# A change to a kernel

A Trainium2 kernel in Tile for eight cores. Each change is traced through the code before it is run; then its result is given, and at the end why.

## The inputs

From the reference program:

~~~python
kernel_name = 'mk_audio_tower_d1_tok_audfeat512_r4_853c15'
~~~

The reference program's inputs, by name, type and shape, before any split over the cores:

~~~text
x: bfloat16 [8, 64, 1000]
L0_tok_W1: bfloat16 [202, 808]
L0_tok_b1: bfloat16 [808]
L0_tok_W2: bfloat16 [808, 128]
L0_tok_b2: bfloat16 [128]
L0_attn_A: bfloat16 [32, 32]
L0_attn_B: bfloat16 [32, 128]
L0_attn_C: bfloat16 [128, 32]
L0_attn_D: bfloat16 [128]
L0_attn_log_dt: bfloat16 [128]
L0_attn_W_out: bfloat16 [128, 128]
L0_attn_b_out: bfloat16 [128]
L0_ffn_Wuz: bfloat16 [256, 128]
L0_ffn_buz: bfloat16 [256]
L0_ffn_Wwz: bfloat16 [256, 256]
L0_ffn_bwz: bfloat16 [256]
L0_ffn_Wur: bfloat16 [256, 128]
L0_ffn_bur: bfloat16 [256]
L0_ffn_Wwr: bfloat16 [256, 256]
L0_ffn_bwr: bfloat16 [256]
L0_ffn_Wu: bfloat16 [256, 128]
L0_ffn_bu: bfloat16 [256]
L0_ffn_Ww: bfloat16 [256, 256]
L0_ffn_bw: bfloat16 [256]
L0_ffn_Wo: bfloat16 [128, 256]
L0_ffn_bo: bfloat16 [128]
~~~

## The kernel

This version passes the check below. Parts that the changes do not touch are left out, as marked.

~~~python
import numpy as np
import ml_dtypes
import concourse.bass as bass
import concourse.tile as tile
from concourse import mybir
from concourse.masks import make_identity
DT = mybir.dt
AF = mybir.ActivationFunctionType
OP = mybir.AluOpType
ET = mybir.EngineType
F32, F16, BF = DT.float32, DT.float16, DT.bfloat16
L = 320
CHUNKS = [(0, 8), (8, 12), (12, 18), (18, 28), (28, 48), (48, 88), (88, 128), (128, 192), (192, 256), (256, 320)]
PARTS = [(0, 64), (64, 128), (128, 256), (256, 320)]
NDBL = 11
PI = float(np.pi)
def _mu(n, a=3e-6):
    out = []
    for _ in range(n):
        out.append(2 / (1 + a))
        r = (1 - a) / (1 + a)
        a = 1 - r * r
    return out
def input_shard_spec():
    return {"x": (("core_a", "core_b", "hbm"), None, None)}
# ... lines 26 to 28 left out
    ph = 2 * np.pi * ((n * k) % 200) / 200
# ... lines 30 to 40 left out
def kernel(tc, ins, outs):
    nc = tc.nc
    from contextlib import ExitStack
    with ExitStack() as es:
        sb = es.enter_context(tc.sbuf_pool(name="sb", bufs=1))
        def T(shape, dt, name):
            return sb.tile(shape, dt, name=name)
        mm = nc.tensor.matmul
        V, A_, G = nc.vector, nc.scalar, nc.gpsimd
# ... lines 50 to 60 left out
        w2 = T([101, 8, 128], BF, "w2")
# ... lines 62 to 68 left out
        boP = T([128, 128], BF, "boP")
        ab16, an16 = T([102, L], F16, "ab16"), T([101, L], F16, "an16")
        ones = T([128, 128], BF, "ones")
# ... lines 72 to 75 left out
        idt, id16, id32 = T([128, 128], BF, "idt"), T([128, 128], F16, "id16"), T([32, 32], F32, "id32")
# ... lines 77 to 113 left out
        U = pk.tile([128, 512], F32, name="U")
        X = pk.tile([128, 512], F32, name="X")
        pro = ExitStack()
        pp = pro.enter_context(tc.psum_pool(name="pp", bufs=1))
        pR, pP, pRE, pIM, pH0, pH1 = [pp.tile([128, 512], F32, name="q" + n) for n in ("R", "P", "RE", "IM", "H0", "H1")]
        PB, gates = {}, []
        def swap():
            pro.close()
            ps = es.enter_context(tc.psum_pool(name="ps", bufs=1))
            for k in "rcz":
                b = ps.tile([128, 2, 512], F32, name="g" + k)
                gates.append(b)
                PB[k] = (b[:, 0, :], b[:, 1, :])
        plan = []
        def op(eng, dur, fn, r, w, pr, rel=0.0):
            plan.append((eng, dur, fn, tuple(r.split()), tuple(w.split()), pr, rel))
        e, dts, mh = T([128, 128], F32, "e"), T([128, 1], F32, "dts"), T([128, 1], F32, "mh")
# ... lines 131 to 141 left out
        AX = mybir.AxisListType.X
        V.memset(AbT[:], 0.0)
        V.memset(BbT[:], 0.0)
        def vop(dur, fn, r, w, pr=0, rel=0.0):
            op("DVE", dur, fn, r, w, pr, rel)
        def pop(dur, fn, r, w, pr=0, rel=0.0):
            op("PE", dur, fn, r, w, pr, rel)
        def aop(dur, fn, r, w, pr=0, rel=0.0):
            op("ACT", dur, fn, r, w, pr, rel)
        def gop(dur, fn, r, w, pr=0, rel=0.0):
            op("POOL", dur, fn, r, w, pr, rel)
# ... lines 153 to 163 left out
        bx = X[:, 0:16].bitcast(F16)
        vop(0.085, lambda: V.tensor_scalar(I2[:], id32[:], 2.0, None, op0=OP.mult), "id32", "I2", 3)
        for k in range(1, NDBL + 1):
            gop(0.1, lambda k=k: G.tensor_scalar(cI[:, k, :], id32[:], float(1 - mu[k]), None, op0=OP.mult), "id32", f"cI{k}", 3, 10.6)
        vop(0.146, lambda: V.tensor_scalar(Mq[:], M[:], Dr[:, 0:1], None, op0=OP.mult), "M Dr", "Mq")
        vop(0.1, lambda: V.transpose(MqT[:], Mq[:]), "Mq", "MqT")
        pop(0.107, lambda: mm(qR, MqT[:], MqT[:], start=True, stop=True), "MqT", "qR")
        vop(0.1, lambda: V.scalar_tensor_tensor(Rm[0][:], qR, -mu[0] / 32, id32[:], op0=OP.mult, op1=OP.add), "qR id32", "R0")
        vop(0.1, lambda: V.tensor_tensor(Pm[0][:], Rm[0][:], id32[:], op=OP.add), "R0 id32", "P0")
        def upd(k):
            b = (k + 1) % 3
            pop(0.107, lambda: mm(qP, Rm[b][:], Pm[k % 2][:], start=True, stop=True), f"R{b} P{k % 2}", "qP")
            vop(0.102, lambda: V.tensor_tensor(Pm[1 - k % 2][:], qP, Pm[k % 2][:], op=OP.add), f"qP P{k % 2}", f"P{1 - k % 2}")
        def dbl(k):
            a, b = k % 3, (k + 1) % 3
            pop(0.107, lambda: mm(qR, Rm[a][:], Rm[a][:], start=True, stop=True), f"R{a}", "qR")
            if k > 0:
                upd(k - 1)
            vop(0.102, lambda: V.scalar_tensor_tensor(Rm[b][:], qR, mu[k + 1], cI[:, k + 1, :], op0=OP.mult, op1=OP.add), f"qR cI{k + 1}", f"R{b}")
        for k in range(NDBL):
            dbl(k)
        upd(NDBL - 1)
        P = Pm[NDBL % 2]
        pn = f"P{NDBL % 2}"
        pB = pR[:, 64:96]
        pop(0.107, lambda: mm(qR, Mq[:], P[:], start=True, stop=True), "Mq " + pn, "qR")
        pop(0.107, lambda: mm(qP, P[:], Mq[:], start=True, stop=True), "Mq " + pn, "qP")
        vop(0.098, lambda: V.tensor_scalar(Xm[:], qR, gain, None, op0=OP.mult), "qR", "Xm")
        vop(0.098, lambda: V.tensor_scalar(XT[:], qP, gain, None, op0=OP.mult), "qP", "XT")
        pop(0.107, lambda: mm(qR, MqT[:], Xm[:], start=True, stop=True), "MqT Xm", "qR")
        vop(0.102, lambda: V.tensor_tensor(Zm[:], I2[:], qR, op=OP.subtract), "I2 qR", "Zm")
        pop(0.107, lambda: mm(qP, Zm[:], XT[:], start=True, stop=True), "Zm XT", "qP")
        vop(0.098, lambda: V.tensor_copy(iT16[:, 0:32], qP), "qP", "iT")
        vop(0.158, lambda: V.scalar_tensor_tensor(AbT[:32, 0:32], qP, Dr2[:, 0:1], id32[:], op0=OP.mult, op1=OP.subtract), "qP Dr2 id32", "AbT")
        pop(0.107, lambda: mm(pR[:, 64:96], bs16[:], iT16[:, 0:32], start=True, stop=True), "bs iT", "qR", 3)
        vop(0.1, lambda: V.tensor_copy(BbT[:, 0:32], pR[:, 64:96]), "qR", "BbT", 3)
        xT = T([128, 2, 384], BF, "xT")
        xb = X[:, :].bitcast(BF)
        ub = U[:, :].bitcast(BF)
        g16 = T([101, 8, L], F16, "g16")
        h = T([128, 3, 128], F32, "h")
        hb2 = T([128, 3, 128], F32, "hb2")
        x1 = T([128, 3, 128], F16, "x1")
        x1T = T([128, 384], F16, "x1T")
        def layernorm(dst, src, nm, eng=None):
            n = src.shape[0]
            p0 = src.base_partition() if callable(src.base_partition) else src.base_partition
            st = T([128, 6], F32, "st" + nm)
            ag = T([128, 2], F32, "ag" + nm)
            rs = T([128, 1], F32, "rs" + nm)
            ve = T([128, 1], F32, "ve" + nm)
            sl = slice(p0, p0 + n)
            ops = [
                lambda: V.bn_stats(st[sl, :], src),
                lambda: V.bn_aggr(ag[sl, :], st[sl, :]),
                lambda: V.tensor_scalar(ve[sl, :], ag[sl, 1:2], 1e-5, None, op0=OP.add),
                lambda: G.tensor_tensor(rs[sl, :], ve[sl, :], nhalf[sl, :], op=OP.pow),
                lambda: (eng or V).tensor_scalar(dst, src, ag[sl, 0:1], rs[sl, 0:1], op0=OP.subtract, op1=OP.mult),
            ]
            return ops
        slices = ((0, 64), (64, L))
        f = {}
# ... lines 226 to 228 left out
        class Tok:
            def __init__(self, q):
                self.q = q
                self.a, self.b = slices[q]
                self.pr = (1, 2)[q]
                self.n = self.b - self.a
                self.RE, self.IM = ((pRE, pIM), (pH0, pH1))[q][0][:101, 0:self.n], ((pRE, pIM), (pH0, pH1))[q][1][:101, 0:self.n]
            def F(self, nm):
                return f[nm, self.q][:]
            def N(self, names):
                if self.q:
                    names = names.replace("pRE", "pH0").replace("pIM", "pH1")
                return " ".join(x if x in ("pRE", "pIM", "pH0", "pH1", "X", "tbl") else f"{x}.{self.q}" for x in names.split())
            def go(self, kind, dur, fn, r, w, rel=0.0, pr=None):
                op(kind, dur, fn, self.N(r), self.N(w), self.pr if pr is None else max(pr, 0), rel)
            def front(self):
                q, a, b, F, RE, IM, go = self.q, self.a, self.b, self.F, self.RE, self.IM, self.go
                n = self.n
                bk, bn, js = ((xb, "X", ((0, 0, 128),)), (ub, "U", ((0, 0, 128), (1, 128, 96), (2, 224, 96))))[q]
                def tr():
                    for j, o, g in js:
                        for kh in range(2):
                            nc.tensor.transpose(bk[:, kh * 320 + o:kh * 320 + o + g], x_sb[:g, j, kh * 128:kh * 128 + 128], idb[:g, :g])
                def dftmm(dst, i, c):
                    kh, j = c // 2, c % 2
                    mm(dst, dft[:, kh, j, i, :], xT[:, kh, a:b], start=(c == 0), stop=(c == 3))
# ... lines 255 to 263 left out
                go("DVE", 0.065 + self.n / 960, lambda: V.tensor_tensor(F("s"), F("re2"), F("im2"), op=OP.add), "re2 im2", "s")
                go("ACT", d, lambda: A_.activation(F("xa"), RE, AF.Abs), "pRE", "xa")
            def root(self):
                F, go = self.F, self.go
                d, dv = 0.095 + self.n / 1200, 0.065 + self.n / 960
                go("ACT", d, lambda: A_.activation(F("ls"), F("s"), AF.Ln, bias=tiny[:101, 0:1]), "s tbl", "ls")
                go("ACT", d - 0.045, lambda: A_.activation(F("r"), F("ls"), AF.Exp, scale=0.5), "ls tbl", "r")
                go("DVE", dv, lambda: V.tensor_tensor(F("den"), F("r"), F("xa"), op=OP.add), "r xa", "den")
                go("ACT", d - 0.045, lambda: A_.activation(F("ls"), F("den"), AF.Ln), "den tbl", "ls")
                go("ACT", d - 0.045, lambda: A_.activation(F("rec"), F("ls"), AF.Exp, scale=-1.0), "ls tbl", "rec")
            def mid(self):
                q, a, b, F, RE, IM, go = self.q, self.a, self.b, self.F, self.RE, self.IM, self.go
                d, dv, dp = 0.145 + self.n / 1200, 0.065 + self.n / 960, (0.23, 0.71)[q]
                go("ACT", d, lambda: A_.activation(F("sx"), RE, AF.Sign, bias=tiny[:101, 0:1]), "pRE", "sx", pr=1 + 2 * q)
                go("DVE", dv, lambda: V.tensor_tensor(F("iq"), IM, F("sx"), op=OP.mult), "pIM sx", "iq", pr=1 + 2 * q)
                go("DVE", dv, lambda: V.tensor_tensor(F("w"), F("iq"), F("rec"), op=OP.mult), "iq rec", "w")
                go("ACT", d, lambda: A_.activation(F("sy"), IM, AF.Sign, bias=tiny[:101, 0:1]), "pIM", "sy", pr=1 + 2 * q)
                go("POOL", dp, lambda: G.tensor_tensor(F("m"), F("sy"), F("sx"), op=OP.mult), "sx sy", "m", pr=1 + 2 * q)
                go("POOL", dp, lambda: G.tensor_tensor(F("q0"), F("sy"), F("m"), op=OP.subtract), "sy m", "q0", pr=1 + 2 * q)
                go("ACT", d - 0.05, lambda: A_.activation(ab16[0:101, a:b], F("r"), AF.Copy, scale=1.0 / 32), "r", "ab16", pr=1 + 2 * q)
            def arc(self):
                a, b, F, go = self.a, self.b, self.F, self.go
                d, dv = 0.095 + self.n / 1200, 0.065 + self.n / 960
                go("ACT", d, lambda: A_.activation(F("at"), F("w"), AF.Arctan), "w tbl", "at", pr=3 * self.q)
                go("DVE", dv, lambda: V.scalar_tensor_tensor(an16[:, a:b], F("q0"), PI / 4, F("at"), op0=OP.mult, op1=OP.add), "q0 at", "an16", pr=3 * self.q)
            def w1(self):
                a, b = self.a, self.b
                for m in range(8):
                    bi = m % 4
                    bn = ("pRE", "pIM", "U", "X")[bi]
                    pm = (pRE, pIM, U, X)[bi][:101, 0:b - a]
                    er = T([101, b - a], F32, f"er{m}")
                    op("PE", self.n * 2 / 1200, lambda m=m, pm=pm: w1mm(m, a, b, pm), "ab16.0 an16.0 w1b", bn, 1)
                    op("ACT", 0.05 + self.n / 1200, lambda pm=pm, er=er: w1erf(er[:], pm), bn + " tbl", f"er{m}", 1)
                    op("DVE", 0.065 + self.n / 960, lambda m=m, pm=pm, er=er: w1g(m, a, b, er[:], pm), f"er{m} {bn}", f"g{m}", 1)
        def w1mm(m, a, b, pm, parts=(0, 1)):
            if 0 in parts:
                mm(pm, w1a[:, m * 101:(m + 1) * 101], ab16[:, a:b], start=True, stop=False)
            if 1 in parts:
                mm(pm, w1b[:, m * 101:(m + 1) * 101], an16[:, a:b], start=False, stop=True)
        def w1erf(er, pm):
            A_.activation(er, pm, AF.Erf, scale=float(32 / np.sqrt(2)))
        def w1g(m, a, b, er, pm):
            V.scalar_tensor_tensor(g16[:, m, a:b], er, 1.0, pm, op0=OP.add, op1=OP.mult)
        class Part:
            def __init__(self, i):
                self.a, self.b = PARTS[i]
                self.j = self.a // 128
                self.o = self.j * 128
                self.p0, self.p1 = self.a - self.o, self.b - self.o
                self.sl = slice(self.p0, self.p1)
                self.ln = layernorm(x1[self.sl, self.j, :], h[self.sl, self.j, :], f"a{i}")
            def w2mm(self, ph, m):
                mm(ph[:self.p1, :], g16[:, m, self.o:self.b], w2[:, m, :], start=(m == 0), stop=(m == 7))
            def hop(self, ph):
                V.scalar_tensor_tensor(h[self.sl, self.j, :], ph[self.sl, :], 16.0, b2bc[self.sl, :], op0=OP.mult, op1=OP.add)
            def hbop(self):
                G.tensor_tensor(hb2[self.sl, self.j, :], h[self.sl, self.j, :], bobc[self.sl, :], op=OP.add)
            def tr(self, tb):
                mm(tb, x1[:self.p1, self.j, :], id16[:self.p1, self.sl], start=True, stop=True)
            def cp(self, tb):
                A_.activation(x1T[:, self.a:self.b], tb, AF.Copy)
            def uB(self):
                mm(U[:, self.a:self.b], BbT[:], x1T[:, self.a:self.b], start=False, stop=True, skip_group_check=True)
            def hb_mm(self, ps=X):
                mm(ps[:self.p1, 384:512], x1T[:, self.o:self.b], WDT[:], start=True, stop=True)
            def hb_add(self, ps=X):
                V.tensor_tensor(hb2[self.sl, self.j, :], ps[self.sl, 384:512], hb2[self.sl, self.j, :], op=OP.add)
        parts = [Part(i) for i in range(4)]
        def w2ln():
            p = parts[0]
            ph, tb = pRE[:, 384:512], U[:, 448:512]
            for m in range(8):
                op("PE", 0.107, lambda m=m: p.w2mm(ph, m), f"g{m} pRE", "pRE", 1, 17.0)
            op("DVE", 0.202, lambda: p.hop(ph), "pRE", "h0", 1)
            op("DVE", 0.202, p.ln[0], "h0", "st0", 1)
            op("POOL", 0.383, p.hbop, "h0", "hb0", 2)
            op("DVE", 0.075, p.ln[1], "st0", "ag0", 1)
            op("DVE", 0.069, p.ln[2], "ag0", "ve0", 1)
            op("POOL", 0.505, p.ln[3], "ve0", "rs0", 1)
            op("DVE", 0.256, p.ln[4], "rs0 ag0 h0", "x10", 1)
            op("PE", 0.107, lambda: p.tr(tb), "x10 id16", "U", 1)
            op("ACT", 0.105, lambda: p.cp(tb), "U", "xt0", 1)
        W = {k: T([128, 2, 256], BF, "W" + k) for k in "rzc"}
        UW = T([128, 3, 256], BF, "UW")
        WoT, wtT = T([128, 2, 128], BF, "WoT"), T([128, 128], BF, "wtT")
        WDT, WCT = T([128, 128], F16, "WDT"), T([128, 128], F16, "WCT")
        V.memset(WCT[:], 0.0)
        d32 = T([128, 1], F32, "d32")
        def wprep(k, rel):
            for ih in range(2):
                for oh in range(2):
                    op("PE", 0.107, lambda ih=ih, oh=oh: nc.tensor.transpose(xb[:, ih * 256 + oh * 128:ih * 256 + oh * 128 + 128], wn[k][:, oh, ih * 128:(ih + 1) * 128], idb), "", "X", 3, rel)
            for ih in range(2):
                op("ACT", 0.264, lambda ih=ih: A_.activation(W[k][:, ih, :], xb[:, ih * 256:(ih + 1) * 256], AF.Copy), "X", f"W{k}{ih}", 3)
        def uprep(rel):
            for i, k in enumerate("rzc"):
                for oh in range(2):
                    op("PE", 0.107, lambda i=i, k=k, oh=oh: nc.tensor.transpose(xb[:, i * 256 + oh * 128:i * 256 + oh * 128 + 128], un[k][:, oh, :], idb), "", "X", 3, rel)
            for i in range(3):
                op("ACT", 0.264, lambda i=i: A_.activation(UW[:, i, :], xb[:, i * 256:(i + 1) * 256], AF.Copy), "X", f"UW{i}", 3)
        def oprep(rel):
            for kh in range(2):
                op("PE", 0.107, lambda kh=kh: nc.tensor.transpose(xb[:, kh * 128:kh * 128 + 128], won[:, kh * 128:(kh + 1) * 128], idb), "", "X", 3, rel)
            op("PE", 0.107, lambda: nc.tensor.transpose(xb[:, 256:384], wout[:], idb), "", "X", 3, rel)
            op("ACT", 0.158, lambda: A_.activation(wtT[:], xb[:, 256:384], AF.Copy), "X", "wtT", 3)
            op("ACT", 0.264, lambda: A_.activation(WoT[:].rearrange("p a b -> p (a b)"), xb[:, 0:256], AF.Copy), "X", "WoT", 3)
            op("POOL", 0.124, lambda: G.tensor_copy(d32[:], d_bf[:]), "", "d32", 3, rel)
            op("PE", 0.107, lambda: mm(X[:32, 256:384], c_bf[:], wtT[:], start=True, stop=True), "wtT", "X", 3)
            op("POOL", 0.574, lambda: G.tensor_scalar(WDT[:], wtT[:], d32[:, 0:1], None, op0=OP.mult), "wtT d32", "WDT", 3)
            op("DVE", 0.198, lambda: V.tensor_copy(WCT[:32, :], X[:32, 256:384]), "X", "WCT", 3)
        t0, t1 = Tok(0), Tok(1)
# ... lines 376 to 402 left out
        def emit_plan():
# ... lines 404 to 406 left out
            for i, (eng, dur, fn, r, w, pr, rel) in enumerate(plan):
# ... lines 408 to 410 left out
                for x in w:
                    if x in lw:
                        deps[i].add((lw[x], 0))
                    for k in rd.get(x, ()):
                        if k != i:
                            deps[i].add((k, 0))
                for x in r:
                    rd.setdefault(x, []).append(i)
                for x in w:
                    lw[x] = i
                    rd[x] = []
            lat = {"PE": 0.197, "ACT": 0.165, "DVE": 0.145, "POOL": 0.2}
            end, free, order = {}, dict.fromkeys(lat, 0.0), []
            todo, last = list(range(n)), False
            while todo:
                cand = []
                for i in todo:
                    if all(d in end for d, _ in deps[i]):
                        eng, dur, fn, r, w, pr, rel = plan[i]
                        t = max([rel, free[eng]] + [end[d] + (0.0 if plan[d][0] == eng and (eng == "PE" or not raw) else lat[plan[d][0]] + (0.1 if pr else 0.0)) for d, raw in deps[i]])
                        cand.append((t, pr, i))
                t0, p0, i0 = min(cand)
                best = min((p, t, i) for t, p, i in cand if t <= t0 + 0.03 and plan[i][0] == plan[i0][0])
                p, t, i = best
                for t2, p2, i2 in cand:
                    if plan[i2][0] == plan[i][0] and p2 < p and p2 <= 1 and t2 < t + plan[i][1] - (0.1 if p2 == 0 else 0.2):
                        p, t, i = p2, t2, i2
                eng, dur = plan[i][0], plan[i][1]
                if eng == "PE":
                    small = plan[i][4][0] in ("qR", "qP")
                    dur += 0.109 * (small != last)
                    last = small
                end[i] = free[eng] = t + dur
                order.append((t, len(order), i))
                todo.remove(i)
            for t, _, i in sorted(order):
                plan[i][2]()
        S = T([128, 384], F16, "S")
        zero = lambda x, d, w="": gop(d, lambda: G.memset(x, 0.0), "", w, 5, 15.0)
        zero(S[:], 0.35, "S")
        hist = T([128, L + 1, 4], F32, "hist")
        V.memset(hist[:, 0, :], 0.0)
        hv = lambda t: hist[:, t, :].rearrange("p (m i) -> p m i", i=2)[:, :, 1]
        hs16 = T([128, 2, 384], F16, "hs16")
        zero(hs16[:], 0.67)
        WS = T([128, 2, 256], F16, "WS")
        two = lambda n, dt: [T([128, 2], dt, n + str(i)) for i in range(2)]
        z, rh = two("z", F32), two("rh", F16)
        four = lambda n: [T([128, 2, 2], F32, n + str(i)) for i in range(2)]
        om, cv = four("om"), four("cv")
        for t in om:
            zero(t[:], 0.03)
        flat = lambda x: x[:].rearrange("p m i -> p (m i)")
        c16 = two("c16", F16)
        vp = [T([128, 2, 2], F16, f"vp{i}") for i in range(2)]
        h1 = T([128, 3, 128], F32, "h1")
        x2 = [T([128, 128], F16, f"x2_{i}") for i in range(2)]
        for t in x2:
            zero(t[:], 0.135)
        x2T = [T([128, 64], F16, f"x2T_{i}") for i in range(2)]
        o32 = T([128, 128], F32, "o32")
        mine = [T([128, 256], BF, "mine0"), T([64, 128], BF, "mine1")]
        every = [T([128, 8, 256], BF, "every0"), T([64, 8, 128], BF, "every1")]
        out = outs[0]
        started = set()
        def wmm(bank, col, w, kh, m, rhs):
            mm(bank[m][:, col:col + 1], w[:, kh, m * 128:(m + 1) * 128], rhs, start=False, stop=True, skip_group_check=True)
        def ssm_mm(k):
            if 0 < k < L:
                mm(U[:, k:k + 1], AbT[:], S[:, k - 1:k], start=False, stop=True, skip_group_check=True)
        def ssm_act(k):
            if k < L:
                A_.activation(S[:, k:k + 1], U[:, k:k + 1], AF.Tanh)
        def bulk(ci, which):
            t0, t1 = CHUNKS[ci]
            for i, k in enumerate("rzc"):
                if k not in which:
                    continue
                for m in range(2):
                    bk = PB[k][m]
                    st = (k, m) not in started
                    started.add((k, m))
                    mm(bk[:, t0:t1], UW[:, i, m * 128:(m + 1) * 128], x2T[ci % 2][:, 0:t1 - t0], start=st, stop=False, skip_group_check=True)
                    mm(bk[:, t0:t1], biasL[:, i, m * 128:(m + 1) * 128], ones[:, 0:t1 - t0], start=False, stop=True, skip_group_check=True)
        class Chunk:
            def __init__(self, ci):
                self.ci = ci
                self.t0, self.t1 = CHUNKS[ci]
                self.j = self.t0 // 128
                self.o = self.j * 128
                p1 = self.p1 = self.t1 - self.o
                self.hh = h1[:p1, self.j, :]
                self.xx = x2[ci % 2]
                self.ln = layernorm(self.xx[:p1, :], self.hh, f"b{ci}")
                self.ps = X[:, 256:256 + self.t1 - self.t0]
            def a_mm(self):
                mm(X[:, 0:128], S[:, self.o:self.o + 128], WCT[:], start=True, stop=True)
            def a_add(self):
                V.tensor_tensor(self.hh, X[:self.p1, 0:128], hb2[:self.p1, self.j, :], op=OP.add)
            def tr(self):
                mm(self.ps, self.xx[:], id16[:, self.t0 - self.o:self.t1 - self.o], start=True, stop=True)
            def cp(self):
                A_.activation(x2T[self.ci % 2][:, 0:self.t1 - self.t0], self.ps, AF.Copy)
        def post0():
            c = Chunk(0)
# ... lines 516 to 521 left out
            vop(0.256, c.ln[4], "lnrs lnag h1", "lnx")
            pop(0.053, c.tr, "lnx", "X")
            aop(0.057, c.cp, "X", "x2T0")
            for i, (k, bn) in enumerate((("z", "pH0 pH1"), ("c", "pRE pIM"), ("r", "qR qP"))):
                pop(0.12, lambda i=i, k=k: (i == 0 and swap(), bulk(0, k)), "x2T0 UW0 UW1 UW2", bn)
        class Filler:
            STEP = 1169
            WIN = {
                "act1": ("ACT", -513, -190, 0),
                "dve0": ("DVE", -277, 10, 1),
                "pool": ("POOL", 576, 1440, 2),
                "pe0": ("PE", -172, 140, 3),
                "pe": ("PE", 328, 550, 5),
                "dve": ("DVE", 72, 278, 4),
            }
            LAT = {("PE", "ACT"): 200, ("PE", "DVE"): 200, ("ACT", "PE"): 226, ("ACT", "DVE"): 204, ("DVE", "PE"): 218, ("DVE", "DVE"): 135,
                   ("DVE", "POOL"): 230, ("POOL", "DVE"): 230, ("POOL", "PE"): 250, ("DVE", "ACT"): 220, ("POOL", "POOL"): 60, ("ACT", "POOL"): 230}
            def __init__(self):
                self.cur, self.items, self.locks = {}, {}, []
            def fit(self, slots, dur, est, after):
                for t in range(max(1, int(est // self.STEP) - 1), 2 * L):
                    for s in slots:
                        eng, w0, w1, o = self.WIN[s]
                        if (t, o) < after:
                            continue
                        st = max(t * self.STEP + w0, self.cur.get((t, s), 0), est)
                        if st + dur <= t * self.STEP + w1:
                            return st, t, s
                raise AssertionError
            def task(self, ops, est=0, after=(0, 0)):
                done, i, first = [], 0, est
                trial, lock = [], None
                e0, pe, pa = est, None, after
                while i < len(ops):
                    slots, dur, fn, lk = ops[i]
                    est = e0 if pe is None else e0 + self.LAT.get((pe, self.WIN[slots[0]][0]), 60)
                    if "a" in lk:
                        mark = (i, e0, pe, pa, est)
                        floor = est
                    if "a" in lk or lock is None:
                        base = est
                    st, t, s = self.fit(slots, dur, base if "a" in lk else est, pa)
                    if "a" in lk:
                        lock = st
                    trial.append((i, st, t, s, dur, fn))
                    self.cur_save = self.cur.get((t, s))
                    hist_cur = ((t, s), self.cur.get((t, s)))
                    self.cur[(t, s)] = st + dur
                    trial[-1] += (hist_cur,)
                    e0, pe, pa = st + dur, self.WIN[s][0], (t, self.WIN[s][3])
                    if "r" in lk:
                        bad = [b for a, b in self.locks if lock < b and a < e0]
                        if bad:
                            while trial and trial[-1][0] >= mark[0]:
                                (key, old) = trial.pop()[6]
                                if old is None:
                                    self.cur.pop(key)
                                else:
                                    self.cur[key] = old
                            i, e0, pe, pa, _ = mark
                            ops = list(ops)
                            e0 = max(bad) - (0 if pe is None else self.LAT.get((pe, self.WIN[ops[i][0][0]][0]), 60)) + 1
                            lock = None
                            continue
                        self.locks.append((lock, e0))
                        lock = None
                    i += 1
                out = []
                for (_, st, t, s, dur, fn, _) in trial:
                    self.items.setdefault((t, s), []).append((st, fn))
                    out.append((st + dur, self.WIN[s][0], (t, self.WIN[s][3])))
                return out
            def run(self, t, slot):
                for _, fn in sorted(self.items.pop((t, slot), []), key=lambda x: x[0]):
                    fn()
        fl = Filler()
        run = fl.run
        PEs, DVs = ("pe0", "pe"), ("dve0", "dve")
        ready = {0: None}
        def plan_part(w1cols, ps):
            a, b = w1cols
            big = b - a > 128
            end = (0, (0, 0))
            er = [T([101, b - a], F32, f"erl{a}{i}") for i in range(2)]
            pm = X[:101, 0:b - a]
            gend = []
            for m in range(8):
                mms = [(PEs, 160, lambda m=m: w1mm(m, a, b, pm, (0,)), "a"), (PEs, 160, lambda m=m: w1mm(m, a, b, pm, (1,)), "")] if big else [(PEs, 107, lambda m=m: w1mm(m, a, b, pm), "a")]
                o = fl.task(mms + [(("act1",), 50 + (b - a) * 5 // 6, lambda m=m: w1erf(er[m % 2][:], pm), ""), (("dve0",) if big else DVs, 66 + (b - a) * 17 // 16, lambda m=m: w1g(m, a, b, er[m % 2][:], pm), "r")])
                gend.append(o[-1])
            g_end, g_after = max(x[0] for x in gend), max(x[2] for x in gend)
            for i in ps:
                p = parts[i]
                ph, tb = X[:, 0:128], X[:, 256:256 + p.b - p.a]
                o = fl.task([(PEs, 214, lambda p=p, ph=ph, m=m: (p.w2mm(ph, m), p.w2mm(ph, m + 1)), "a" if m == 0 else "") for m in (0, 2, 4, 6)]
                            + [(DVs, 202, lambda p=p, ph=ph: p.hop(ph), "r")], g_end + 218, g_after)
                e, _, af = o[-1]
                fl.task([(("pool",), 383, p.hbop, "")], e + 230, af)
                o = fl.task([(DVs, 202, p.ln[0], ""), (DVs, 75, p.ln[1], ""), (DVs, 69, p.ln[2], ""), (("pool",), 505, p.ln[3], ""), (("dve0",), 256, p.ln[4], ""),
                             (PEs, 107, lambda p=p, tb=tb: p.tr(tb), "a"), (("act1",), 50 + (p.b - p.a) * 5 // 6, lambda p=p, tb=tb: p.cp(tb), "r"), (PEs, 107, p.uB, "")], e + 135, af)
                print("uB", p.a, "needed", (p.a - 8) // 2, "placed", o[-1][2])
                x = fl.task([(PEs, 107, p.hb_mm, "a"), (DVs, 202, p.hb_add, "r")], o[-2][0] + 226, o[-2][2])
                ready[i] = x[-1]
        def plan_chunk(ci):
            c = Chunk(ci)
            n = c.t1 - c.t0
            st = (c.t1 - nssm + 1) // 2
            est, af = st * fl.STEP + 200, (st, 2)
            part = max(i for i, (a, b) in enumerate(PARTS) if a < c.t1)
            add_est, add_af = (ready[part][0] + 135, ready[part][2]) if ready[part] else (0, (0, 0))
            o = fl.task([(("pe",), 107, c.a_mm, "a"), (DVs, 202, c.a_add, "r")], max(est, add_est), max(af, add_af))
            e, _, af = o[-1]
            o = fl.task([(DVs, 202, c.ln[0], ""), (DVs, 75, c.ln[1], ""), (DVs, 69, c.ln[2], ""), (("pool",), 505, c.ln[3], ""), (DVs, 200, c.ln[4], ""),
                         (PEs, 53, c.tr, "a"), (("act1",), 50 + n * 5 // 6, c.cp, "r")], e + 135, af)
            e, _, af = o[-1]
            d = 4 * max(27, n * 5 // 6)
            bs = [fl.task([(sl, d, lambda k=k: bulk(ci, k), "")], e + 226, af)[0][2] for k, sl in (("r", ("pe",)), ("c", ("pe0",)), ("z", ("pe",)))]
            print("chunk", c.t0, "deadline", c.t0 - 1, "placed", max(bs))
        def plan_out(t0, t1):
            j = t0 // 128
            sl = slice(t0 - j * 128, t1 - j * 128)
            def cv():
                A_.activation(hs16[:, :, t0:t1], hist[:, t0 + 1:t1 + 1, :].rearrange("p t (m i) -> p m t i", i=2)[:, :, :, 1], AF.Copy)
            def om_a():
                for kh in range(2):
                    mm(X[:, 128:256], hs16[:, kh, j * 128:(j + 1) * 128], WoT[:, kh, :], start=(kh == 0), stop=False)
            def om_b():
                mm(X[:, 128:256], ones[:], boP[:], start=False, stop=True)
            def sg():
                A_.activation(o32[sl, :], X[sl, 128:256], AF.Sigmoid)
            def ad():
                G.tensor_tensor(mn(t0, t1), o32[sl, :], h1[sl, j, :], op=OP.add)
            fl.task([(("act1",), 200, cv, ""), (("pe",), 214, om_a, "a"), (PEs, 107, om_b, ""), (("act1",), 158, sg, "r"), (("pool",), 410, ad, "")],
                    (t1 + 1) * fl.STEP - 513, (t1 + 1, 0))
        def mn(t0, t1):
            j = t0 // 128
            sl = slice(t0 - j * 128, t1 - j * 128)
            return mine[1][sl, :] if j == 2 else mine[0][sl, j * 128:(j + 1) * 128]
        def hs_copy(t0, t1):
            A_.activation(hs16[:, :, t0:t1], hist[:, t0 + 1:t1 + 1, :].rearrange("p t (m i) -> p m t i", i=2)[:, :, :, 1], AF.Copy)
        def gather(g):
            k, p0, p1 = ((0, 0, 128), (1, 0, 32), (1, 32, 64))[g]
            ev = every[k][p0:p1, :, :]
            cc.remote_dma_broadcast_einops(ev, mine[k][p0:p1, :], remote_sem=cc.sems[g], repeat="R p f -> S p R f")
            cc.wait_inc(cc.sems[g], 16, acquire=[ev])
            for j in ((0, 1), (2,), (2,))[g]:
                nc.sync.dma_start(out=out[:, j * 128 + p0:j * 128 + p1, :].rearrange("r p d -> p r d"), in_=ev[:, :, (j % 2) * 128:(j % 2) * 128 + 128])
        coll = ExitStack()
        nssm = CHUNKS[0][1]
        for k in range(nssm):
            if k:
                pop(0.027, lambda k=k: ssm_mm(k), "S AbT U", "U")
            aop(0.052, lambda k=k: ssm_act(k), "U tbl", "S")
        post0()
        with tc.manual_schedule(engines={ET.PE, ET.Activation, ET.DVE, ET.Pool}):
            emit_plan()
            RR, CC, ZZ = gates
# ... lines 679 to 685 left out
            plan_part((128, 320), (2, 3))
            for ci in range(6, len(CHUNKS)):
                plan_chunk(ci)
            for t0 in range(0, 256, 64):
                plan_out(t0, t0 + 64)
            plan_out(256, 288)
            for t in range(L):
                a, b = t % 2, 1 - t % 2
                RP = slice(408 + 2 * a, 410 + 2 * a)
                if t > 0:
                    for kh in range(2):
                        for m in range(2):
                            wmm(PB["r"], t, WS, kh, m, c16[b][:, kh:kh + 1])
                    ssm_act(cur)
                    cur += 1
                    run(t, "act1")
                    if t == L - 1:
                        mm(X[:, 128:256], ones[:], boP[:], start=True, stop=False)
                    for kh in range(2):
                        V.tensor_tensor(vp[b][:, kh, 1:2], om[b][:, kh, 1:2], c16[b][:, kh:kh + 1], op=OP.mult)
                    V.tensor_tensor_scan(hist[:, t, :], flat(om[b]), flat(cv[b]), 0.0, op0=OP.mult, op1=OP.add)
                    if t == L - 1:
                        hs_copy(288, t)
                    for kh, m in ((0, 1), (1, 0), (1, 1)):
                        wmm(PB["z"], t, W["z"], kh, m, vp[b][:, kh, 0:1])
                    ssm_mm(cur)
                    for kh in range(2):
                        for m in range(2):
                            wmm(PB["z"], t, W["z"], kh, m, vp[b][:, kh, 1:2])
                    A_.activation(RR[:, 0, RP], RR[:, :, t], AF.Sigmoid)
                    ssm_act(cur)
                    cur += 1
                    run(t, "dve0")
                    V.tensor_tensor(rh[a][:], RR[:, 0, RP], hv(t), op=OP.mult)
                A_.activation(om[a][:, 0, 1:2], ZZ[:, 0, t:t + 1], AF.Sigmoid, scale=-1.0)
                A_.activation(z[a][:], ZZ[:, :, t], AF.Sigmoid)
                A_.activation(om[a][:, 1, 1:2], ZZ[:, 1, t:t + 1], AF.Sigmoid, scale=-1.0)
                G.tensor_tensor(vp[a][:, :, 0], z[a][:], hv(t), op=OP.mult)
                G.tensor_tensor(cv[a][:, :, 1], z[a][:], hv(t), op=OP.mult)
                run(t, "pool")
                if t == 240:
                    cc = coll.enter_context(tc.collective(replica_groups=[list(range(8))], shared_outs=[x[:] for x in every], sems=3))
                if t in (262, 294):
                    gather(t // 280)
                run(t, "pe0")
                ssm_mm(cur)
                if t > 0:
                    for m in range(2):
                        for kh in range(2):
                            wmm(PB["c"], t, W["c"], kh, m, rh[a][:, kh:kh + 1])
                if t < L - 1:
                    A_.activation(WS[:, 0, 192:256], W["r"][:, 0, 192:256], AF.Copy, scale=om[a][:, 0, 1:2])
                for m in range(2):
                    A_.activation(c16[a][:, m:m + 1], PB["c"][m][:, t:t + 1], AF.Tanh)
                A_.activation(cv[a][:, :, 0], CC[:, :, t], AF.Tanh)
                run(t, "dve")
                run(t, "pe")
                if t < L - 1:
                    V.tensor_scalar(WS[:, 0, 0:192], W["r"][:, 0, 0:192], om[a][:, 0, 1:2], None, op0=OP.mult)
                    V.tensor_scalar(WS[:, 1, :], W["r"][:, 1, :], om[a][:, 1, 1:2], None, op0=OP.mult)
                    for kh in range(2):
                        for m in range(2):
                            wmm(PB["r"], t + 1, W["r"], kh, m, vp[a][:, kh, 0:1])
                    wmm(PB["z"], t + 1, W["z"], 0, 0, vp[a][:, 0, 0:1])
            a = (L - 1) % 2
            V.tensor_tensor_scan(hist[:, L, :], flat(om[a]), flat(cv[a]), 0.0, op0=OP.mult, op1=OP.add)
            hs_copy(L - 1, L)
            for kh in range(2):
                mm(X[:, 128:256], hs16[:, kh, 256:384], WoT[:, kh, :], start=False, stop=(kh == 1))
            A_.activation(o32[32:64, :], X[32:64, 128:256], AF.Sigmoid)
            V.tensor_tensor(mn(288, 320), o32[32:64, :], h1[32:64, 2, :], op=OP.add)
        gather(2)
        coll.close()
~~~

## The check

Each version is built for the chip and then run in the instruction-level simulator with its race detector on. The run must end, and the outputs must be finite and agree with the reference within bounds. A version can fail by a data race, a semaphore race, a deadlock, NaN or inf, wrong values, a read of memory that it has not written, or a refusal by the build. The simulator fills memory that was never written with NaN and refuses most reads of bytes that still belong to an earlier tile. Tile gives a tile its slot at its first write; tiles of one tag take their slots in the order in which the code first writes them, while other ready work may be reordered; a deadlock over slots is found when the kernel is built.

## Change 1, to the kernel above

~~~diff
--- before.py
+++ after.py
@@ -200,11 +200,14 @@
         xT = T([128, 2, 384], BF, "xT")
         xb = X[:, :].bitcast(BF)
         ub = U[:, :].bitcast(BF)
-        g16 = T([101, 8, L], F16, "g16")
+        g16 = T([101, 8, 384], F16, "g16")
+        G.memset(g16[:, :, L:384], 0.0)
         h = T([128, 3, 128], F32, "h")
         hb2 = T([128, 3, 128], F32, "hb2")
         x1 = T([128, 3, 128], F16, "x1")
         x1T = T([128, 384], F16, "x1T")
+        G.memset(x1T[:, L:384], 0.0)
+        G.memset(x1[64:128, 2, :], 0.0)
         def layernorm(dst, src, nm, eng=None):
             n = src.shape[0]
             p0 = src.base_partition() if callable(src.base_partition) else src.base_partition
@@ -312,21 +315,22 @@
                 self.o = self.j * 128
                 self.p0, self.p1 = self.a - self.o, self.b - self.o
                 self.sl = slice(self.p0, self.p1)
+                self.pf = 128 if i else 64
                 self.ln = layernorm(x1[self.sl, self.j, :], h[self.sl, self.j, :], f"a{i}")
             def w2mm(self, ph, m):
-                mm(ph[:self.p1, :], g16[:, m, self.o:self.b], w2[:, m, :], start=(m == 0), stop=(m == 7))
+                mm(ph[:self.pf, :], g16[:, m, self.o:self.o + self.pf], w2[:, m, :], start=(m == 0), stop=(m == 7))
             def hop(self, ph):
                 V.scalar_tensor_tensor(h[self.sl, self.j, :], ph[self.sl, :], 16.0, b2bc[self.sl, :], op0=OP.mult, op1=OP.add)
             def hbop(self):
                 G.tensor_tensor(hb2[self.sl, self.j, :], h[self.sl, self.j, :], bobc[self.sl, :], op=OP.add)
             def tr(self, tb):
-                mm(tb, x1[:self.p1, self.j, :], id16[:self.p1, self.sl], start=True, stop=True)
+                mm(tb, x1[:self.pf, self.j, :], id16[:self.pf, self.sl], start=True, stop=True)
             def cp(self, tb):
                 A_.activation(x1T[:, self.a:self.b], tb, AF.Copy)
             def uB(self):
                 mm(U[:, self.a:self.b], BbT[:], x1T[:, self.a:self.b], start=False, stop=True, skip_group_check=True)
             def hb_mm(self, ps=X):
-                mm(ps[:self.p1, 384:512], x1T[:, self.o:self.b], WDT[:], start=True, stop=True)
+                mm(ps[:self.pf, 384:512], x1T[:, self.o:self.o + self.pf], WDT[:], start=True, stop=True)
             def hb_add(self, ps=X):
                 V.tensor_tensor(hb2[self.sl, self.j, :], ps[self.sl, 384:512], hb2[self.sl, self.j, :], op=OP.add)
         parts = [Part(i) for i in range(4)]
@@ -451,8 +455,9 @@
         hist = T([128, L + 1, 4], F32, "hist")
         V.memset(hist[:, 0, :], 0.0)
         hv = lambda t: hist[:, t, :].rearrange("p (m i) -> p m i", i=2)[:, :, 1]
-        hs16 = T([128, 2, 384], F16, "hs16")
-        zero(hs16[:], 0.67)
+        hs16 = T([128, 2, 256], F16, "hs16")
+        hsL = T([128, 128, 4], F16, "hsL")
+        zero(hsL[:], 0.45)
         WS = T([128, 2, 256], F16, "WS")
         two = lambda n, dt: [T([128, 2], dt, n + str(i)) for i in range(2)]
         z, rh = two("z", F32), two("rh", F16)
@@ -532,8 +537,9 @@
                 "pool": ("POOL", 576, 1440, 2),
                 "pe0": ("PE", -172, 140, 3),
                 "pe": ("PE", 328, 550, 5),
-                "dve": ("DVE", 72, 278, 4),
+                "dve": ("DVE", 72, 205, 4),
             }
+            TIGHT = dict(WIN, dve=("DVE", 72, 278, 4))
             LAT = {("PE", "ACT"): 200, ("PE", "DVE"): 200, ("ACT", "PE"): 226, ("ACT", "DVE"): 204, ("DVE", "PE"): 218, ("DVE", "DVE"): 135,
                    ("DVE", "POOL"): 230, ("POOL", "DVE"): 230, ("POOL", "PE"): 250, ("DVE", "ACT"): 220, ("POOL", "POOL"): 60, ("ACT", "POOL"): 230}
             def __init__(self):
@@ -541,7 +547,7 @@
             def fit(self, slots, dur, est, after):
                 for t in range(max(1, int(est // self.STEP) - 1), 2 * L):
                     for s in slots:
-                        eng, w0, w1, o = self.WIN[s]
+                        eng, w0, w1, o = (self.TIGHT if self.tight else self.WIN)[s]
                         if (t, o) < after:
                             continue
                         st = max(t * self.STEP + w0, self.cur.get((t, s), 0), est)
@@ -599,6 +605,7 @@
         PEs, DVs = ("pe0", "pe"), ("dve0", "dve")
         ready = {0: None}
         def plan_part(w1cols, ps):
+            fl.tight = w1cols[0] == 64
             a, b = w1cols
             big = b - a > 128
             end = (0, (0, 0))
@@ -618,11 +625,12 @@
                 e, _, af = o[-1]
                 fl.task([(("pool",), 383, p.hbop, "")], e + 230, af)
                 o = fl.task([(DVs, 202, p.ln[0], ""), (DVs, 75, p.ln[1], ""), (DVs, 69, p.ln[2], ""), (("pool",), 505, p.ln[3], ""), (("dve0",), 256, p.ln[4], ""),
-                             (PEs, 107, lambda p=p, tb=tb: p.tr(tb), "a"), (("act1",), 50 + (p.b - p.a) * 5 // 6, lambda p=p, tb=tb: p.cp(tb), "r"), (PEs, 107, p.uB, "")], e + 135, af)
+                             (PEs, 107, lambda p=p, tb=tb: p.tr(tb), "a"), (("act1",), 50 + (p.b - p.a) * 5 // 6, lambda p=p, tb=tb: p.cp(tb), "r"), (("pe",), 107, p.uB, "")], e + 135, af)
                 print("uB", p.a, "needed", (p.a - 8) // 2, "placed", o[-1][2])
                 x = fl.task([(PEs, 107, p.hb_mm, "a"), (DVs, 202, p.hb_add, "r")], o[-2][0] + 226, o[-2][2])
                 ready[i] = x[-1]
         def plan_chunk(ci):
+            fl.tight = ci < 5
             c = Chunk(ci)
             n = c.t1 - c.t0
             st = (c.t1 - nssm + 1) // 2
@@ -640,25 +648,28 @@
         def plan_out(t0, t1):
             j = t0 // 128
             sl = slice(t0 - j * 128, t1 - j * 128)
-            def cv():
-                A_.activation(hs16[:, :, t0:t1], hist[:, t0 + 1:t1 + 1, :].rearrange("p t (m i) -> p m t i", i=2)[:, :, :, 1], AF.Copy)
             def om_a():
                 for kh in range(2):
-                    mm(X[:, 128:256], hs16[:, kh, j * 128:(j + 1) * 128], WoT[:, kh, :], start=(kh == 0), stop=False)
+                    mm(X[:, 128:256], hs_tile(kh, j), WoT[:, kh, :], start=(kh == 0), stop=False)
             def om_b():
                 mm(X[:, 128:256], ones[:], boP[:], start=False, stop=True)
             def sg():
                 A_.activation(o32[sl, :], X[sl, 128:256], AF.Sigmoid)
             def ad():
                 G.tensor_tensor(mn(t0, t1), o32[sl, :], h1[sl, j, :], op=OP.add)
-            fl.task([(("act1",), 200, cv, ""), (("pe",), 214, om_a, "a"), (PEs, 107, om_b, ""), (("act1",), 158, sg, "r"), (("pool",), 410, ad, "")],
+            fl.task([(("act1",), 200, lambda: hs_copy(t0, t1), ""), (("pe",), 214, om_a, "a"), (PEs, 107, om_b, ""), (("act1",), 158, sg, "r"), (("pool",), 410, ad, "")],
                     (t1 + 1) * fl.STEP - 513, (t1 + 1, 0))
         def mn(t0, t1):
             j = t0 // 128
             sl = slice(t0 - j * 128, t1 - j * 128)
             return mine[1][sl, :] if j == 2 else mine[0][sl, j * 128:(j + 1) * 128]
+        def hs_tile(kh, j):
+            return hsL[:, :, 2 * kh + 1] if j == 2 else hs16[:, kh, j * 128:(j + 1) * 128]
+        def odd(x):
+            return x.rearrange("p t (m i) -> p m t i", i=2)[:, :, :, 1]
         def hs_copy(t0, t1):
-            A_.activation(hs16[:, :, t0:t1], hist[:, t0 + 1:t1 + 1, :].rearrange("p t (m i) -> p m t i", i=2)[:, :, :, 1], AF.Copy)
+            dst = odd(hsL[:, t0 - 256:t1 - 256, :]) if t0 >= 256 else hs16[:, :, t0:t1]
+            A_.activation(dst, odd(hist[:, t0 + 1:t1 + 1, :]), AF.Copy)
         def gather(g):
             k, p0, p1 = ((0, 0, 128), (1, 0, 32), (1, 32, 64))[g]
             ev = every[k][p0:p1, :, :]
@@ -699,13 +710,9 @@
                     ssm_act(cur)
                     cur += 1
                     run(t, "act1")
-                    if t == L - 1:
-                        mm(X[:, 128:256], ones[:], boP[:], start=True, stop=False)
                     for kh in range(2):
                         V.tensor_tensor(vp[b][:, kh, 1:2], om[b][:, kh, 1:2], c16[b][:, kh:kh + 1], op=OP.mult)
                     V.tensor_tensor_scan(hist[:, t, :], flat(om[b]), flat(cv[b]), 0.0, op0=OP.mult, op1=OP.add)
-                    if t == L - 1:
-                        hs_copy(288, t)
                     for kh, m in ((0, 1), (1, 0), (1, 1)):
                         wmm(PB["z"], t, W["z"], kh, m, vp[b][:, kh, 0:1])
                     ssm_mm(cur)
@@ -720,6 +727,8 @@
                 A_.activation(om[a][:, 0, 1:2], ZZ[:, 0, t:t + 1], AF.Sigmoid, scale=-1.0)
                 A_.activation(z[a][:], ZZ[:, :, t], AF.Sigmoid)
                 A_.activation(om[a][:, 1, 1:2], ZZ[:, 1, t:t + 1], AF.Sigmoid, scale=-1.0)
+                if t == L - 1:
+                    hs_copy(288, t)
                 G.tensor_tensor(vp[a][:, :, 0], z[a][:], hv(t), op=OP.mult)
                 G.tensor_tensor(cv[a][:, :, 1], z[a][:], hv(t), op=OP.mult)
                 run(t, "pool")
@@ -735,11 +744,13 @@
                             wmm(PB["c"], t, W["c"], kh, m, rh[a][:, kh:kh + 1])
                 if t < L - 1:
                     A_.activation(WS[:, 0, 192:256], W["r"][:, 0, 192:256], AF.Copy, scale=om[a][:, 0, 1:2])
-                for m in range(2):
+                for m in range(2 if t < L - 1 else 0):
                     A_.activation(c16[a][:, m:m + 1], PB["c"][m][:, t:t + 1], AF.Tanh)
                 A_.activation(cv[a][:, :, 0], CC[:, :, t], AF.Tanh)
                 run(t, "dve")
                 run(t, "pe")
+                if t == L - 2:
+                    mm(X[:, 128:256], ones[:], boP[:], start=True, stop=False)
                 if t < L - 1:
                     V.tensor_scalar(WS[:, 0, 0:192], W["r"][:, 0, 0:192], om[a][:, 0, 1:2], None, op0=OP.mult)
                     V.tensor_scalar(WS[:, 1, :], W["r"][:, 1, :], om[a][:, 1, 1:2], None, op0=OP.mult)
@@ -748,10 +759,9 @@
                             wmm(PB["r"], t + 1, W["r"], kh, m, vp[a][:, kh, 0:1])
                     wmm(PB["z"], t + 1, W["z"], 0, 0, vp[a][:, 0, 0:1])
             a = (L - 1) % 2
-            V.tensor_tensor_scan(hist[:, L, :], flat(om[a]), flat(cv[a]), 0.0, op0=OP.mult, op1=OP.add)
-            hs_copy(L - 1, L)
+            V.tensor_tensor_scan(hsL[:, 63, :], flat(om[a]), flat(cv[a]), 0.0, op0=OP.mult, op1=OP.add)
             for kh in range(2):
-                mm(X[:, 128:256], hs16[:, kh, 256:384], WoT[:, kh, :], start=False, stop=(kh == 1))
+                mm(X[:, 128:256], hs_tile(kh, 2), WoT[:, kh, :], start=False, stop=(kh == 1))
             A_.activation(o32[32:64, :], X[32:64, 128:256], AF.Sigmoid)
             V.tensor_tensor(mn(288, 320), o32[32:64, :], h1[32:64, 2, :], op=OP.add)
         gather(2)
~~~

### Trace

1. Hunks in order.
 - `g16` grows from 320 to 384 columns, with a Pool memset of 320:384.
 - Pool memsets are added for `x1T[:, 320:384]` and `x1[64:128, 2, :]`.
 - `Part.pf` (64 for part 0, else 128) replaces `p1` in `w2mm`, `tr` and `hb_mm`.
 - `hs16` shrinks to [128, 2, 256] and its `zero` is dropped. `hsL` [128, 128, 4] F16 is new and zeroed.
 - Filler window "dve" ends at 205, with a `TIGHT` table that keeps 278; `fit` chooses by `self.tight`.
 - `plan_part` and `plan_chunk` set `fl.tight`, and `uB` is confined to "pe".
 - `plan_out` uses `hs_copy` and `hs_tile`, where `hs_copy` sends t0 >= 256 to `hsL`.
 - The tail moves: the `boP` matmul goes to t = 318, `hs_copy(288, t)` moves later, `c16` is skipped at t = 319, and the last scan writes `hsL[:, 63, :]`.

2. Padded parts. Part 3 is (256, 320): j = 2, o = 256, p0 = 0, p1 = 64, pf = 128. `w2mm` reads `g16[:, m, 256:384]`. Columns 256:320 come from `w1g` in `plan_part((128, 320), ...)`, and 320:384 come from the new memset. Part 2 has o = 128 and p1 = 128, so it is unchanged. Part 1 has o = 0 and p1 = 128, also unchanged. Part 0 keeps 64. The new columns are written, so `w2mm` closes.

3. Does `tr` of part 3 read unwritten rows? It reads `x1[:128, 2, :]` against `id16[:128, 0:64]`. Rows 0:64 come from `ln[4]`, and rows 64:128 from `G.memset(x1[64:128, 2, :], 0.0)`. The identity rows 64:128 are zero in columns 0:64, so the product is right. `hb_mm` reads `x1T[:, 256:384]`, whose last 64 columns are memset. Pool writes SBUF here, which is legal. Closed.

4. `hs16` without its memset. The first output task is `plan_out(0, 64)`, with j = 0. Its copy is `hs_copy(0, 64)`; since t0 < 256 the destination is `hs16[:, :, 0:64]`. The next operation is `mm(X[:, 128:256], hs_tile(kh, j), WoT[:, kh, :], ...)`, and `hs_tile(kh, 0)` returns `hs16[:, kh, 0:128]`. Who has written columns 64:128?

5. The other writer of those columns is `hs_copy(64, 128)`, from `plan_out(64, 128)`. That task has the earliest place `(t1 + 1, 0)` = (129, 0). It copies `hist[:, 65:129, :]`, so its placement is no accident of the filler. The first task starts from (65, 0). Its `om_a` is in "pe", which `fit` takes at the first step with room. Could it be delayed to 129? The gap is 64 steps, and "pe" is a 222-wide window each step against a duration of 214. Even with contention around part 2 and the chunks, a delay of 64 steps is not credible.

6. Does another line cover `hs16`? The old `zero(hs16[:], 0.67)` was the one printed line that wrote all of it before the recurrence; the diff replaces it by `zero(hsL[:], 0.45)`, a different tile. `hs16` is allocated after `emit_plan` is defined, and every later printed write to it goes through `hs_copy`. So columns 64:128 for both kh have no writer when the first `om_a` reads them. The same happens for j = 1: `plan_out(128, 192)` reads 128:256 with only 128:192 written.

7. Is the read harmless because the rows are unused? The stationary columns 64:128 produce output rows 64:128 of `X[:, 128:256]`. `sg` reads only `X[0:64, 128:256]`, so finite output rows would survive, and the next group's start flag overwrites the rest. The operand is nevertheless a real matmul read of 64 unwritten columns on 128 partitions for each kh. It holds NaN in the simulator and puts NaN in PSUM. The check counts such a matmul's read of memory the version has not written as a failure, regardless of later use. This stays open as the finding.

8. `hsL`. It is zeroed over [128, 128, 4], so `hsL[:, :, 2*kh+1]` has a zero pad in indices 64:128. `plan_out(256, 288)` writes indices 0:32 odd, `hs_copy(288, 319)` writes 32:63 from `hist[:, 289:320, :]`, and the final scan writes index 63. Hist index 319 is written by the scan at loop t = 319, before the moved copy in the same trip. The step is 4 F16 elements, inside the step range the Trainium skill (TensorE page) gives for fast weight load. Closed.

9. Tail order. The `boP` matmul at t = 318 opens the group in X columns 128:256 with `start=True`. `plan_out(256, 288)` starts from step 289 and needs a few steps, so its sigmoid should be past. The start clears bits of bank X over the quadrants, as the PSUM page of the Trainium skill says, but only the two final matmuls accumulate there afterwards. At t = 319 `c16` is not written. Its consumers are the next trip's `vp` and `wmm`, and there is no next trip. Closed.

10. Filler windows. With "dve" at 72..205, 133 wide, the 202-long operations go to "dve0" (287 wide). A `w1g` of 192 columns costs 66 + 204 = 270 and fits. Chunk 5 (48, 88) is untight: `a_mm` at 40, `a_add` at 41, `ln[0]` at 42, `ln[1]` in dve 42, `ln[2]` in dve0 43, Pool 43, `ln[4]` at 45, `tr` in pe 45, `cp` at 46. Bulk r then runs in pe 46 and z in pe 47 (two of 132 do not fit one 222 window). Trip 47 runs "pe" before the `wmm` for column 48, so the deadline is just met without contention. The calls for parts 1 and chunks 1 to 5 fall in left-out lines, so exact contention is not decided here. `fl.tight` is set by both planners before their tasks.

11. Weighing. The unwritten half of `hs16` is read at about step 65 on every schedule, before any effect of the tail. Late bulk chunks remain only a possibility. The same fault could show as NaN on the way, but its first event is the matmul's read of never-written columns. The forecast is a refusal for a read of memory never written.

Verdict before the run: it reads memory that it has not written, or goes out of bounds (chance of passing: 12 in 100).

### Result

The version read memory that it had not written, or went out of bounds.

~~~text
concourse.bass_interp.WorkerFailure: Worker process crashed during simulation: 1 (exit code 1), 2 (exit code 1), 3 (exit code 1), 4 (exit code 1), 5 (exit code 1), 6 (exit code 1), 7 (exit code 1), 8 (exit code 1)
Worker 1 raised RuntimeError: Attempt to read data for sbuf tensor hs16_296 (id: 135) accessed memory that's partially uninitialized
(The other workers' errors are in this exception's `raised`, and on stderr.)
~~~

## Trying a fix

Steps 4 to 6 found it: `hs16_296` is the tile `hs16`, partly uninitialized because `om_a` of `plan_out(0, 64)` reads columns 0:128 with only 0:64 copied. Its dropped memset must return beside that of `hsL`; one line also covers columns 192:256 for j = 1.

~~~diff
--- before.py
+++ after.py
@@ -457,4 +457,5 @@
         hv = lambda t: hist[:, t, :].rearrange("p (m i) -> p m i", i=2)[:, :, 1]
         hs16 = T([128, 2, 256], F16, "hs16")
+        zero(hs16[:], 0.45)
         hsL = T([128, 128, 4], F16, "hsL")
         zero(hsL[:], 0.45)
~~~

The memset writes all 512 elements per partition of `hs16` in `emit_plan`, before any `hs_copy` or `om_a`, so both half-filled reads find zeros. It takes no space and adds one Pool operation of lowest priority to the plan. The remaining risk lies in what the first fault hid: bulk or `uB` placed past its deadline under the narrower windows, which would give wrong values, or the new tail. By the trace's steps 8 to 10 these hold or are just met. Chance of passing: 85 in 100.

The patched version passed the check.

The run confirms that the read was the only fault the check met; nothing was run on a chip. The patch only quiets the check: the zeros reach output rows that `sg` never reads, so the results stay the same. It takes back one part of the change, the dropping of the memset of `hs16`, and keeps the rest. The forecast's "just met" rests on step 10, which leaves contention in left-out lines open.

## Why change 1 failed

The rule is the check's own: a plain matmul's read of memory that the version has not written fails, whatever becomes of the product. Before the change, `zero(hs16[:], 0.67)` met it by writing the whole tile ahead of the recurrence.

On a chip, columns 64:128 are the stationary operand's columns, since by the TensorE page of the Trainium skill the product is `lhsT.T @ rhs`. They feed only rows 64:128 of `X[:, 128:256]`, while `sg` reads rows 0:64. The task for 64:128 later writes those columns and restarts the group with `start=(kh == 0)`. So only the checker objects; not run on a chip.

The trace in hindsight. The forecast was right, and steps 4 to 6 decided it: first reader, next writer, removed `zero`. Step 7's "puts NaN in PSUM" did not come about: the simulator raised its error at the read itself.

Step 9 is incomplete at "its sigmoid should be past. The start clears bits of bank X over the quadrants": by the PSUM page of the Trainium skill the start also overwrites the columns it writes, here 128:256. Its doubt about order was left at "should", resting on a guess about placement; the passing run leaves the values right.

Step 10 says chunk 5 is "untight", which `fl.tight = ci < 5` bears out, but its deadline is met only "without contention", since some calls lie in left-out lines. The patched version keeps the narrowed window and its values agree, which settles that doubt for the simulator. The paddings of steps 2, 3 and 8 passed too.

To carry over. When a tile is split or shrunk and its whole-tile memset moves to the new tile, find for each remaining full-width read who has written every column before it, even those whose results nobody uses.
